# A change to a kernel

A Trainium2 kernel in raw Bass. Each change is traced through the code before it is run; then its result is given, and at the end why.

## The kernel

This version passes the check below. Parts that the changes do not touch are left out, as marked.

~~~python
from contextlib import ExitStack
import concourse.bass as bass
from concourse import mybir
ALU = mybir.AluOpType
ACT = mybir.ActivationFunctionType
F32 = mybir.dt.float32
I32 = mybir.dt.int32
P = 128
CH = 256
TT = CH // P
# ... lines 11 to 16 stand in the diff
F2_STAT = 1
F2_NORM = 27
F1_RES = 34
F2_EVAC = 36
F2_SILU = (41, 44, 47, 50, 53, 55)
MULT = -1
M_STAT = 56
M_NORM = 58
F2_RES = 62
def hybrid_block_kernel(
    nc, x, w_rvk, w_out, decay, first, idx, lut, w_in, conv_w, conv_b, w_x, w_dt, b_dt, a_log, d_skip, w_o, inner, out
):
    N, H = x.shape
    KH = H // P
    NC = N // CH
    SEQ = NC // 2
    E = w_in.shape[1] // 2
    ME = E // P
    S = a_log.shape[2]
    R = w_dt.shape[0]
    KC = conv_w.shape[2]
    IN = inner
    MI = -(-IN // P)
    LAST = IN - (MI - 1) * P
    GU = KH * IN
    WF = 2 * GU + MI * H
    PIECES = WF // DEC
    NP = (MI + 1) // 2
    NE = S * ME // 2
    assert WF == idx.shape[1] and WF % DEC == 0 and PIECES == 2 * NC and R == P and KC == 4
    def least(n):
        return max(n, 0) if isinstance(n, int) else n
    x_t = x.rearrange("(c t p) d -> c p t d", t=TT, p=P)
    out_t = out.rearrange("(c t p) d -> c p t d", t=TT, p=P)
    x1_d = nc.dram_tensor("x1_scratch", (N, H), F32, kind="Internal").ap().rearrange("(c t p) d -> c p t d", t=TT, p=P)
    x2_d = nc.dram_tensor("x2_scratch", (N, H), F32, kind="Internal").ap().rearrange("(c t p) d -> c p t d", t=TT, p=P)
    bc_d = nc.dram_tensor("bc_scratch", (NC, 2, S, CH), F32, kind="Internal").ap()
    with ExitStack() as ctx:
        sem = lambda name: ctx.enter_context(nc.semaphore(name))
        def buf(stack, name, shape, dt=F32):
            return stack.enter_context(nc.sbuf_tensor(name, [P] + shape, dt))
# ... lines 58 to 60 left out
        wd = wffn[:, 2 * GU:WF].rearrange("p (k n) -> p k n", k=MI)
        ident = buf(ctx, "ident", [P])
# ... lines 63 to 88 left out
        with ExitStack() as pa:
# ... lines 90 to 109 left out
            M = buf(pa, "M", [KH, CH])
# ... lines 111 to 117 left out
            trP = pa.enter_context(nc.psum_tensor("trP", [P, KH, CH], F32))
            rvkP = [pa.enter_context(nc.psum_tensor(f"rvkP{s}", [P, KH, CH], F32)) for s in range(2)]
            outP = pa.enter_context(nc.psum_tensor("outP", [P, TT, H], F32))
# ... lines 121 to 131 left out
            def _(sp):
# ... lines 133 to 141 left out
                def store_piece(c, more):
                    for h in range(2):
# ... lines 144 to 147 left out
                        if more:
# ... lines 149 to 178 left out
            def _(pool):
                nc.gpsimd.memset(ident[:], 0.0).then_inc(ident_zero, 1)
                nc.gpsimd.memset(mhalf[:], -0.5).then_inc(const_ready, 1)
                pool.wait_ge(ident_zero, 1)
                nc.gpsimd.affine_select(out=ident[:], in_=ident[:], compare_op=ALU.not_equal, fill=1.0, base=0,
# ... lines 184 to 188 left out
                def step(c, s, front, back):
# ... lines 190 to 192 left out
                    if back:
# ... lines 194 to 202 left out
                        nc.gpsimd.tensor_tensor(M[:], EK[:], vv[s][:], ALU.mult).then_inc(a_kv, 1)
                        pool.wait_ge(a_mix, c + 1)
                        pool.wait_ge(a_kv, c + 1)
                        nc.gpsimd.tensor_tensor(vv[s][:], MB[:], vv[s][:], ALU.mult).then_inc(a_bv, 1)
                        pool.wait_ge(a_pq, 2 * KH * (c + 1))
                        nc.gpsimd.tensor_tensor(Z[:], MA[:], pX[:, :, 0:CH], ALU.mult).then_inc(a_oldp, 1)
# ... lines 209 to 211 left out
                        nc.gpsimd.tensor_tensor(Z[:], Z[:], sg[s][:], ALU.mult).then_inc(a_nsig, 1)
# ... lines 213 to 215 left out
                        nc.gpsimd.tensor_tensor(MB[:], M[:], MA[:], ALU.mult).then_inc(a_nt, 1)
                        pool.wait_ge(a_rec, c + 1)
                        pool.wait_ge(a_out, c)
                        nc.gpsimd.tensor_tensor(yT[:], Z[:], MB[:], ALU.mult).then_inc(a_y, 1)
                steps_a(step, pool)
            @block.scalar
            def _(act):
                act.wait_ge(par_loaded, 80)
                nc.scalar.activation(dec[:], dec[:], ACT.Exp).then_inc(setup_step, 1)
                def step(c, s, front, back):
                    f, sf = c + 1, 1 - s
                    if front:
                        act.wait_ge(a_tr, f + 1)
                        act.wait_ge(a_rvk, 3 * f)
                        nc.scalar.activation(xnT[:], trP[:], ACT.Copy).then_inc(a_xnT, 1)
# ... lines 231 to 248 left out
                    if front:
# ... lines 250 to 252 left out
                        nc.scalar.activation(kk[sf][:], rvkP[sf][:], ACT.Copy).then_inc(a_evac, 1)
                    if back:
                        act.wait_ge(a_den, c + 1)
                        act.wait_ge(a_oldp, c + 1)
                        nc.scalar.activation(MA[:], M[:], ACT.Ln).then_inc(a_ln, 1)
                        act.wait_ge(a_ln, c + 1)
                        nc.scalar.activation(MA[:], MA[:], ACT.Exp, scale=-1.0).then_inc(a_r0, 1)
                    if front:
# ... lines 261 to 265 left out
                        nc.scalar.activation(vv[sf][:], rvkP[sf][:], ACT.Copy).then_inc(a_evac, 1)
                steps_a(step, act)
            @block.tensor
            def _(pe):
                pe.wait_ge(const_ready, 2)
                pe.wait_ge(par_loaded, 80)
                def product(c):
                    pe.wait_ge(a_y, c + 1)
                    pe.wait_ge(a_resid, c)
                    for t in range(TT):
                        for k in range(KH):
                            last = nc.tensor.matmul(outP[:, t, :], yT[:, k, t * P:(t + 1) * P], wo1[:, k, :],
                                                    start=(k == 0), stop=(k == KH - 1))
                    last.then_inc(a_out, 1)
                def step(c, s, front, back):
                    f, sf = c + 1, 1 - s
                    if front:
                        pe.wait_ge(a_xn, TT * (f + 1))
                        pe.wait_ge(a_xnT, f)
                        for k in range(KH):
                            for t in range(TT):
                                last = nc.tensor.transpose(trP[:, k, t * P:(t + 1) * P], xn[:, t, k * P:(k + 1) * P], ident[:])
                        last.then_inc(a_tr, 1)
                    if back and not (isinstance(c, int) and c == 0):
                        product(c - 1)
                    if front:
                        pe.wait_ge(a_xnT, f + 1)
                        for g, part in enumerate((2, 0, 1)):
                            pe.wait_ge(a_evac, least(3 * f + g - 1))
                            for m in range(KH):
                                for k in range(KH):
                                    last = nc.tensor.matmul(rvkP[(sf + g) % 2][:, m, :], wr[:, k, part * H + m * P:part * H + (m + 1) * P],
                                                            xnT[:, k, :], start=(k == 0), stop=(k == KH - 1))
                            last.then_inc(a_rvk, 1)
# ... lines 300 to 302 left out
            def _(dve):
# ... lines 304 to 312 left out
                V.tensor_scalar(dec[:], dec[:], -1.0, None, ALU.mult).then_inc(setup_step, 1)
                lutI = lutS[:].bitcast(I32).rearrange("p (a b) -> p a b", b=2)
                V.tensor_tensor(lutX[:], lutI[:, :, 0], lutI[:, :, 1], ALU.bitwise_xor)
                V.tensor_scalar(nfst[:], fst[:], -1.0, None, ALU.mult).then_inc(setup_step, 1)
                dve.wait_ge(setup_step, 4)
                def alone(semaphore, count):
                    dve.wait_ge(semaphore, count)
                    V.memset(tick[:], 0.0)
                def decode(c, h):
# ... lines 322 to 326 left out
                    def pick(dst, b, src, k=0):
                        if k:
                            alone(dec_step, 18 * q + k)
                        return V.copy_predicated(dst[:], bit[b][:], src[:])
# ... lines 331 to 352 left out
                def resid(c):
                    dve.wait_ge(a_out, c + 1)
                    dve.wait_ge(xr_loaded, 16 * (c + 1))
                    V.tensor_tensor(XR[:], outP[:], XR[:], ALU.add).then_inc(a_resid, 1)
# ... lines 357 to 366 left out
                def norm(g, s):
                    dve.wait_ge(a_rstd, g + 1)
                    dve.wait_ge(a_tr, g)
                    for t in range(TT):
                        V.tensor_scalar(xn[:, t, :], X[s][:, t, :], mv[:, t, 0:1], rstd[:, t:t + 1],
                                        ALU.subtract, ALU.mult).then_inc(a_xn, 1)
                def step(c, s, front, back):
# ... lines 374 to 381 left out
                    if back:
# ... lines 383 to 385 left out
                        V.tensor_scalar(oX[:, :, 0:1], oX[:, :, CH:CH + 1], keep[:, bass.ds(c, 1)], floor[:, bass.ds(c, 1)],
                                        ALU.mult, ALU.add).then_inc(a_carry, 1)
                        V.tensor_scalar(pX[:, :, 0:1], pX[:, :, CH:CH + 1], keep[:, bass.ds(c, 1)], None, ALU.mult).then_inc(a_carry, 1)
                        V.tensor_scalar(qX[:, :, 0:1], qX[:, :, CH:CH + 1], keep[:, bass.ds(c, 1)], None, ALU.mult).then_inc(a_carry, 1)
# ... lines 390 to 398 left out
                        for m in range(KH):
                            V.tensor_tensor_scan(pX[:, m, 1:CH + 1], EO[:, m, :], M[:, m, :], pX[:, m, 0:1], ALU.mult, ALU.add).then_inc(a_pq, 1)
                            V.tensor_tensor_scan(qX[:, m, 1:CH + 1], EO[:, m, :], EK[:, m, :], qX[:, m, 0:1], ALU.mult, ALU.add).then_inc(a_pq, 1)
                        dve.wait_ge(a_mix, c + 1)
                        dve.wait_ge(a_pq, 2 * KH * (c + 1))
                        V.tensor_tensor(M[:], MA[:], qX[:, :, 0:CH], ALU.mult).then_inc(a_old, 1)
                        dve.wait_ge(a_old, c + 1)
                        V.tensor_tensor(M[:], M[:], MB[:], ALU.add).then_inc(a_den, 1)
                        if not (isinstance(c, int) and c == 0):
                            resid(c - 1)
                        more = front and not (isinstance(c, int) and c == NC - 2)
                        if more:
# ... lines 411 to 413 left out
                        if more:
                            norm(c + 2, s)
                        dve.wait_ge(a_nt, c + 1)
                        V.scalar_tensor_tensor(MB[:], MB[:], 2.0, MA[:], ALU.subtract, ALU.mult, reverse0=True).then_inc(a_rec, 1)
                steps_a(step, dve)
                resid(NC - 1)
        win = buf(ctx, "win", [KH, 2 * E])
        wx = buf(ctx, "wx", [ME, R + 2 * S])
        wdt = buf(ctx, "wdt", [E])
        wo = buf(ctx, "wo", [ME, H])
        cw = buf(ctx, "cw", [ME, KC])
        cb = buf(ctx, "cb", [ME])
        bdt = buf(ctx, "bdt", [ME])
        dsk = buf(ctx, "dsk", [ME])
        A = buf(ctx, "A", [ME, S])
        XM = buf(ctx, "XM", [TT, H])
        X3 = buf(ctx, "X3", [TT, H])
        nrm = buf(ctx, "nrm", [TT, H])
        nT = buf(ctx, "nT", [KH, CH])
        hT = buf(ctx, "hT", [MI, CH])
        U = buf(ctx, "U", [ME, CH])
        delta = buf(ctx, "delta", [ME, CH])
        yacc = buf(ctx, "yacc", [ME, CH])
        sgm = buf(ctx, "sgm", [ME, CH])
        bcS = buf(ctx, "bcS", [CH])
        dtl = buf(ctx, "dtl", [CH])
        xext = [buf(ctx, f"xext{s}", [2, CH + KC - 1]) for s in range(2)]
        cc = buf(ctx, "cc", [ME, KC - 1])
        hc = buf(ctx, "hc", [S, ME])
# ... lines 443 to 445 left out
        W = [ctx.enter_context(nc.psum_tensor(f"W{s}", [P, 4, CH], F32)) for s in range(2)]
        D = ctx.enter_context(nc.psum_tensor("D", [P, ME, CH], F32))
# ... lines 448 to 453 left out
        n_tr, n_T = sem("n_tr"), sem("n_T")
        f_gu, f_silu, f_h, f_out, f_res = sem("f_gu"), sem("f_silu"), sem("f_h"), sem("f_out"), sem("f_res")
        m_x, m_ext, m_tap, m_in, m_conv, m_cc = sem("m_x"), sem("m_ext"), sem("m_tap"), sem("m_in"), sem("m_conv"), sem("m_cc")
        m_u, m_skip, m_g, m_sg, m_bc, m_bcS = sem("m_u"), sem("m_skip"), sem("m_g"), sem("m_sg"), sem("m_bc"), sem("m_bcS")
        m_dt, m_dtl, m_dp, m_abs, m_relu = sem("m_dt"), sem("m_dtl"), sem("m_dp"), sem("m_abs"), sem("m_relu")
        m_exp, m_ln, m_delta, m_du = sem("m_exp"), sem("m_ln"), sem("m_delta"), sem("m_du")
        s_dA, s_dBu, s_scan, s_hc = sem("s_dA"), sem("s_dBu"), sem("s_scan"), sem("s_hc")
        s_prod, s_hC, s_acc = sem("s_prod"), sem("s_hC"), sem("s_acc")
        m_y, m_out, m_res = sem("m_y"), sem("m_out"), sem("m_res")
        def early(i):
            return ("F1", 1) if isinstance(i, int) and i == 0 else ("F1", i + 2)
        def late(i):
            return ("F1", 2) if isinstance(i, int) and i == 0 else ("F2", i - 1)
        norms, ffns, loads = [("F1", 0), ("M", 0)], [("F1", 0)], [("x1", 0)]
        for i in range(NC):
            norms += [early(i)] * (i + 2 < NC) + [late(i)] + [("M", i + 1)] * (i + 1 < NC)
            ffns += [early(i)] * (i + 2 < NC) + [late(i)]
            loads += [("x1", i + 2)] * (i + 2 < NC) + [("x2", i + 1)] * (0 < i < NC - 1)
        norms, ffns = norms + [("F2", NC - 1)], ffns + [("F2", NC - 1)]
        def number(order, kind, chunk):
            if isinstance(chunk, int):
                return order.index((kind, chunk))
            lo = {"F1": 3, "F2": 0, "M": 2, "x1": 3, "x2": 2}[kind]
            at = [order.index((kind, n)) for n in range(lo, lo + NC - 3)]
            step = at[1] - at[0]
            assert at == list(range(at[0], at[-1] + 1, step))
            return chunk * step + (at[0] - lo * step)
        norm_no = lambda kind, chunk: number(norms, kind, chunk)
        ffn_no = lambda kind, chunk: number(ffns, kind, chunk)
        load_no = lambda kind, chunk: number(loads, kind, chunk)
        def steps_b(step, eng):
            step(0, False, True, True)
            with eng.Fori(1, NC - 2) as i:
                step(i, True, True, True)
            step(NC - 2, True, False, True)
            step(NC - 1, True, False, False)
        def places(f1):
            if f1:
# ... lines 492 to 497 stand in the diff
            @block.sync
            def _(sp):
                sp.dma_start(XM[:], x1_d[0]).then_inc(xm_loaded, 16)
                for t, d in ((A, a_log), (cw, conv_w), (cb, conv_b), (bdt, b_dt), (dsk, d_skip)):
                    sp.dma_start(t[:], d).then_inc(small_loaded, 16)
                sp.dma_start(X3[:], x1_d[1]).then_inc(x3_loaded, 16)
                sp.dma_start(win[:], w_in.rearrange("(k p) n -> p k n", p=P)).then_inc(wts_loaded, 16)
                sp.dma_start(wx[:], w_x.rearrange("(k p) n -> p k n", p=P)).then_inc(wts_loaded, 16)
                sp.dma_start(wdt[:], w_dt).then_inc(wts_loaded, 16)
                sp.dma_start(wo[:], w_o.rearrange("(k p) n -> p k n", p=P)).then_inc(wts_loaded, 16)
                def keep_x2(i, rows_):
                    sp.wait_ge(f_res, ffn_no("F1", i) + 1)
                    sp.wait_ge(small_loaded, 80)
                    sp.dma_start(x2_d[i], rows_[:]).then_inc(x2_stored, 16)
                def load_x2(i, stored):
                    sp.wait_ge(x2_stored, 16 * stored)
                    sp.wait_ge(small_loaded, 80)
                    sp.dma_start(XM[:], x2_d[i]).then_inc(xm_loaded, 16)
                def step(i, back, f1, more):
                    if f1:
                        sp.wait_ge(n_done, TT * (norm_no("M", i) + 1))
                        sp.wait_ge(small_loaded, 80)
                        sp.dma_start(XM[:], x1_d[i + 2]).then_inc(xm_loaded, 16)
                    elif more:
                        sp.wait_ge(n_done, TT * (norm_no("M", i) + 1))
                        load_x2(i + 1, NC)
                    sp.wait_ge(m_bcS, i + 1)
                    sp.wait_ge(small_loaded, 80)
                    sp.dma_start(bc_d[i].rearrange("a n t -> (a n) t"), bcS[0:2 * S, :]).then_inc(bc_stored, 16)
                    sp.wait_ge(bc_stored, 16 * (i + 1))
                    sp.wait_ge(small_loaded, 80)
                    for n in range(S):
# ... lines 530 to 533 left out
                        if n == 10 and f1:
                            if back:
                                keep_x2(i + 2, XM)
                            else:
                                keep_x2(1, X3)
                        if n == 12 and f1 and back:
                            load_x2(i + 1, i + 3)
                    if not back:
                        keep_x2(2, XM)
                        sp.wait_ge(n_done, TT * (norm_no("M", 1) + 1))
                        sp.wait_ge(x2_stored, 16 * 3)
                    if back:
                        sp.wait_ge(f_res, ffn_no("F2", i - 1) + 1)
                        sp.wait_ge(small_loaded, 80)
                        sp.dma_start(out_t[i - 1], X3[:]).then_inc(out_stored, 16)
                        sp.wait_ge(out_stored, 16 * i)
                        sp.wait_ge(small_loaded, 80)
                    sp.dma_start(X3[:], x2_d[i]).then_inc(x3_loaded, 16)
                keep_x2(0, XM)
                sp.wait_ge(x2_stored, 16)
                steps_b(step, sp)
                sp.wait_ge(f_res, ffn_no("F2", NC - 1) + 1)
                sp.dma_start(out_t[NC - 1], X3[:]).then_inc(out_stored, 16)
                sp.wait_ge(out_stored, 16 * NC)
            @block.gpsimd
            def _(pool):
                def root(L):
                    pool.wait_ge(n_veps, L + 1)
                    pool.wait_ge(n_done, TT * L)
                    nc.gpsimd.tensor_tensor(rstd[:], veps[:], mhalf[:], ALU.pow).then_inc(n_rstd, 1)
                def step(i, back, f1, more):
                    at = places(f1)
                    if f1:
                        root(norm_no(*early(i)))
                    def outer(e):
                        n, j = divmod(e, 4)
                        slot = n % 3
                        if j == 0:
                            pool.wait_ge(bc_loaded[slot], 16 * ((6 if slot == 0 else 5) * i + n // 3 + 1))
                        if e < 4:
                            pool.wait_ge(m_du, 4 * i + e + 1)
                        else:
                            pool.wait_ge(s_scan, 2 * NE * i + 2 * (e - 3))
                        nc.gpsimd.tensor_tensor(dBu[e % 4][:], U[:, 2 * j:2 * j + 2, :], BC[slot][:, 0:1, :].to_broadcast([P, 2, CH]),
                                                ALU.mult).then_inc(s_dBu, 1)
                    def add(e):
                        n, j = divmod(e, 4)
                        r = 3 * n + j
                        pool.wait_ge(s_prod, NE * i + e + 1)
                        if r == 0:
                            pool.wait_ge(m_skip, ME * (i + 1))
                        if r >= 3:
                            pool.wait_ge(s_acc, 3 * S * i + r - 2)
                        y = yacc[:, 2 * j:2 * j + 2, :]
                        nc.gpsimd.tensor_tensor(y, y, prod[r % 2][:], ALU.add).then_inc(s_acc, 1)
                    for e in range(4):
                        outer(e)
                    for e in range(NE):
                        if e + 4 < NE:
                            outer(e + 4)
                        if e % 4 < 3:
                            add(e)
                        if e == F2_STAT:
                            root(norm_no(*late(i)))
                        if more and e == at["m_stat"]:
                            root(norm_no("M", i + 1))
                for L in range(2):
                    root(L)
                steps_b(step, pool)
                root(norm_no("F2", NC - 1))
# ... lines 604 to 613 stand in the diff
                    else:
# ... lines 615 to 628 stand in the diff
                        for h in range(2):
                            m = 2 * q + h
                            N_.activation(U[:, m, :], src[:, a + h, :], ACT.Identity, bias=cb[:, m:m + 1],
                                          scale=cw[:, m, KC - 1:KC]).then_inc(m_tap, 1)
                    for q in range(ME // 2):
# ... lines 634 to 643 stand in the diff
                    for m in range(ME):
                        N_.activation(yacc[:, m, :], U[:, m, :], ACT.Identity, scale=dsk[:, m:m + 1]).then_inc(m_skip, 1)
                    act.wait_ge(s_scan, 2 * NE * i)
                    at = places(f1)
                    for k in range(ME // 2 + 2):
                        if k < 4:
                            act.wait_ge(m_dp, 4 * i + k + 1)
                            for h in range(2):
                                m = 2 * k + h
                                N_.activation(dBu[k][:, h, :], D[:, m, :], ACT.Abs, bias=bdt[:, m:m + 1]).then_inc(m_abs, 1)
                        if 1 <= k < 5:
                            act.wait_ge(m_abs, ME * i + 2 * k)
                            N_.activation(dBu[k - 1][:], dBu[k - 1][:], ACT.Exp, scale=-1.0).then_inc(m_exp, 1)
                        if k >= 2:
                            act.wait_ge(m_exp, 4 * i + k - 1)
                            N_.activation(dBu[k - 2][:], dBu[k - 2][:], ACT.Ln, bias=1.0).then_inc(m_ln, 1)
                    for e in range(NE):
                        n, j = divmod(e, 4)
                        if e >= 4:
                            act.wait_ge(s_prod, NE * i + e - 3)
                        else:
                            act.wait_ge(m_delta, 4 * i + e + 1)
                        for m in (2 * j, 2 * j + 1):
                            N_.activation(D[:, m, :], delta[:, m, :], ACT.Exp, scale=A[:, m, n:n + 1]).then_inc(s_dA, 1)
                        for h in range(2):
# ... lines 669 to 697 stand in the diff
                def chain(dst, terms):
# ... lines 699 to 750 stand in the diff
                        project(i - 1, 0)
# ... lines 752 to 762 stand in the diff
                    for m in range(ME):
                        last = chain(D[:, m, :], [(wdt[:, m * P:(m + 1) * P], dtl[:])])
                        if m % 2:
                            last.then_inc(m_dp, 1)
                    if back:
                        project(i - 1, 1)
                    pe.wait_ge(m_bcS, i + 1)
                    for h in range(2):
# ... lines 771 to 794 stand in the diff
                def alone(semaphore, count):
                    dve.wait_ge(semaphore, count)
                    V.memset(tick[:], 0.0)
                def stats(L, rows_):
                    dve.wait_ge(n_done, TT * L)
                    for t in range(TT):
                        V.bn_stats(bnst[:, t, :], rows_[:, t, :]).then_inc(n_stat, 1)
                    alone(n_stat, TT * (L + 1))
                    for t in range(TT):
                        V.bn_aggr(mv[:, t, :], bnst[:, t, :]).then_inc(n_var, 1)
                    dve.wait_ge(n_var, TT * (L + 1))
                    V.tensor_scalar(veps[:], mv[:, :, 1], EPS, None, ALU.add).then_inc(n_veps, 1)
                def norm(L, rows_):
                    dve.wait_ge(n_rstd, L + 1)
# ... lines 809 to 825 stand in the diff
                    dve.wait_ge(s_prod, NE * (i + 1))
                    dve.wait_ge(m_sg, 2 * (i + 1))
                    for h in range(2):
                        g = sgm[:, 4 * h:4 * h + 4, :]
# ... lines 830 to 836 stand in the diff
                    dve.wait_ge(m_conv, 24 * i + 6 * max(q - 1, 0))
                    dve.wait_ge(m_cc, 4 * i + max(q - 1, 0))
                    V.tensor_copy(x_[:, :, 0:KC - 1], cq).then_inc(m_in, 1)
                    dve.wait_ge(m_tap, ME * i + 2 * q + 2)
                    dve.wait_ge(m_in, 4 * i + q + 1)
                    for k in range(KC - 1):
                        for h in range(2):
                            m = 2 * q + h
                            if k:
                                dve.wait_ge(m_conv, 24 * i + 6 * q + 2 * (k - 1) + h + 1)
                            V.scalar_tensor_tensor(U[:, m, :], x_[:, h, k:k + CH], cw[:, m, k:k + 1], U[:, m, :],
                                                   ALU.mult, ALU.add).then_inc(m_conv, 1)
                    V.tensor_scalar(cq, x_[:, :, CH:CH + KC - 1], keep[:, bass.ds(i + 1, 1)], None, ALU.mult).then_inc(m_cc, 1)
                def step(i, back, f1, more):
                    at = places(f1)
                    for q in range(ME // 2):
                        conv(i, q)
                    if f1:
                        if back:
                            dve.wait_ge(xm_loaded, 16 * (load_no("x1", i + 2) + 1))
                        else:
                            dve.wait_ge(x3_loaded, 16)
                        early_rows = XM if back else X3
                        stats(norm_no(*early(i)), early_rows)
                        dve.wait_ge(n_tr, norm_no("M", i) + 1)
                        norm(norm_no(*early(i)), early_rows)
                    dve.wait_ge(s_dA, 2 * NE * i)
                    for m in range(ME):
                        dve.wait_ge(m_abs, ME * i + m + 2 - m % 2)
                        V.tensor_scalar(delta[:, m, :], D[:, m, :], bdt[:, m:m + 1], 0.0, ALU.add, ALU.max).then_inc(m_relu, 1)
                    for j in range(ME // 2):
                        pair = slice(2 * j, 2 * j + 2)
                        dve.wait_ge(m_ln, 4 * i + j + 1)
                        dve.wait_ge(m_relu, ME * i + 2 * (j + 1))
                        V.tensor_tensor(delta[:, pair, :], delta[:, pair, :], dBu[j][:], ALU.add).then_inc(m_delta, 1)
                        dve.wait_ge(m_skip, ME * (i + 1))
                        dve.wait_ge(m_bc, i + 1)
                        dve.wait_ge(m_delta, 4 * i + j + 1)
                        V.tensor_tensor(U[:, pair, :], U[:, pair, :], delta[:, pair, :], ALU.mult).then_inc(m_du, 1)
                    if back:
                        out_resid(i - 1)
                    def scan(e, m):
# ... lines 879 to 882 left out
                        V.tensor_tensor_scan(D[:, m, :], D[:, m, :], dBu[e % 4][:, m % 2, :], hc[:, n, m:m + 1],
                                             ALU.mult, ALU.add).then_inc(s_scan, 1)
                    def save(e):
                        n, j = divmod(e, 4)
                        dve.wait_ge(s_scan, 2 * NE * i + 2 * e + 2)
                        V.tensor_scalar(hc[:, n, 2 * j:2 * j + 2], D[:, 2 * j:2 * j + 2, CH - 1], keep[:, bass.ds(i + 1, 1)], None,
                                        ALU.mult).then_inc(s_hc, 1)
                    def times_c(e):
# ... lines 891 to 894 left out
                        if j < 3:
                            dve.wait_ge(s_acc, 3 * S * i + max(r - 1, 0))
                            V.tensor_tensor(prod[r % 2][:], h_, c_, ALU.mult).then_inc(s_prod, 1)
                        else:
                            dve.wait_ge(s_hc, NE * i + e + 1)
                            V.tensor_tensor(h_, h_, c_, ALU.mult).then_inc(s_hC, 1)
                    def add(e):
                        dve.wait_ge(m_skip, ME * (i + 1))
                        dve.wait_ge(s_prod, NE * i + e - 3)
                        dve.wait_ge(s_hC, S * i + e // 4 + 1)
                        V.tensor_tensor(yacc[:, 6:8, :], D[:, 6:8, :], yacc[:, 6:8, :], ALU.add).then_inc(s_prod, 1)
                    for e in range(NE + 4):
                        j = e % 4
                        if e < NE:
                            scan(e, 2 * j)
                        if 1 <= e <= NE:
                            save(e - 1)
                        if e < NE:
                            scan(e, 2 * j + 1)
                        if 2 <= e <= NE + 1 and (e - 2) % 4 == 3:
                            add(e - 2)
                        if 1 <= e <= NE:
                            times_c(e - 1)
                        if e == NE + 1:
                            gate_y(i)
                        late_rows = X3 if back else XM
                        if e == F2_STAT:
                            if back:
                                dve.wait_ge(m_res, i)
                            else:
                                dve.wait_ge(xm_loaded, 16 * (load_no("x1", 2) + 1))
                            stats(norm_no(*late(i)), late_rows)
                        if e == at["norm"]:
                            if f1:
                                dve.wait_ge(f_h, NP * (ffn_no(*early(i)) + 1))
                            else:
                                dve.wait_ge(n_tr, norm_no("M", i) + 1)
# ... lines 932 to 944 stand in the diff
                            else:
                                dve.wait_ge(f_res, ffn_no(*early(i)) + 1)
                            stats(norm_no("M", i + 1), XM if back else X3)
                        if more and e == at["m_norm"]:
                            dve.wait_ge(f_h, NP * (ffn_no(*late(i)) + 1))
                            norm(norm_no("M", i + 1), XM if back else X3)
                V.memset(hc[:], 0.0)
                V.memset(cc[:], 0.0).then_inc(b_setup, 1)
                dve.wait_ge(b_setup, 2)
                V.tensor_scalar(A[:], A[:], -1.0, None, ALU.mult).then_inc(b_setup, 1)
                dve.wait_ge(xm_loaded, 16)
# ... lines 956 to 963 stand in the diff
                norm(1, XM)
                steps_b(step, dve)
                out_resid(NC - 1)
                L, F = norm_no("F2", NC - 1), ffn_no("F2", NC - 1)
                dve.wait_ge(m_res, NC)
                dve.wait_ge(f_h, NP * F)
# ... lines 970 to 977 stand in the diff
    import concourse.bacc as bacc
    from concourse.bass_utils import run_bass_kernel_spmd
    ffn, mamba, rwkv = "L0_ffn_", "L0_attn_b_", "L0_attn_a_"
    x = np.asarray(a[rwkv + "x"])
    B, T, H = x.shape
    def columns(v):
        v = np.asarray(v)
        return np.moveaxis(v.reshape((-1, P) + v.shape[1:]), 0, 1)
    gate, up, down = (np.asarray(a[ffn + n]) for n in ("gate_idx", "up_idx", "down_idx"))
    inner = gate.shape[0]
    tiles = -(-inner // P)
    down = np.pad(down.T, ((0, tiles * P - inner), (0, 0)))
    idx = np.concatenate([columns(w).reshape(P, -1) for w in (gate.T, up.T, down)], axis=1)
    arrays = dict(
        x=x.reshape(B * T, H),
        w_rvk=np.asarray(a[rwkv + "W_rvk"]).T,
        w_out=np.asarray(a[rwkv + "W_out"]).T,
        decay=columns(a[rwkv + "time_decay"]),
        first=columns(a[rwkv + "time_first"]),
        idx=idx,
        lut=np.asarray(a[ffn + "lut"]),
        w_in=np.asarray(a[mamba + "in_proj_w"]).T,
        conv_w=columns(np.asarray(a[mamba + "conv_w"])[:, 0]),
        conv_b=columns(a[mamba + "conv_b"]),
        w_x=np.asarray(a[mamba + "x_proj_w"]).T,
        w_dt=np.asarray(a[mamba + "dt_proj_w"]).T,
        b_dt=columns(a[mamba + "dt_proj_b"]),
        a_log=columns(a[mamba + "A_log"]),
        d_skip=columns(a[mamba + "D_param"]),
        w_o=np.asarray(a[mamba + "out_proj_w"]).T,
    )
    arrays = {n: np.ascontiguousarray(v) for n, v in arrays.items()}
    nc = bacc.Bacc("TRN2", target_bir_lowering=False, num_devices=1)
    args = {n: nc.dram_tensor(n, v.shape, mybir.dt.from_np(v.dtype), kind="ExternalInput").ap() for n, v in arrays.items()}
    out = nc.dram_tensor("out", (B * T, H), F32, kind="ExternalOutput").ap()
# ... lines 1013 to 1015 left out
~~~

## The check

Each version is built for the chip and then run in the instruction-level simulator with its race detector on. The run must end, and the outputs must be finite and agree with the reference within bounds. A version can fail by a data race, a semaphore race, a deadlock, NaN or inf, wrong values, a read of memory that it has not written, or a refusal by the build. The simulator fills memory that was never written with NaN and refuses most reads of bytes that still belong to an earlier tile.

## Change 1, to the kernel above

~~~diff
--- before.py
+++ after.py
@@ -11,6 +11,7 @@
 EPS = 1e-5
 FLOOR = -1e38
 DEC = 520
+TURN_AT = 6
 G_SILU = (5, 8)
 F1_EVAC = 9
 F1_SILU = (13, 16, 19, 22, 25, 27)
@@ -492,6 +493,9 @@
                 return dict(norm=F2_NORM, evac=F2_EVAC, silu=F2_SILU, res=F2_RES, m_stat=M_STAT, m_norm=M_NORM, m_evac=NE)
             return dict(norm=F2_STAT + 1, evac=F1_EVAC + 2, silu=[e + 3 for e in F1_SILU], res=F1_RES + 3,
                         m_stat=F1_RES - 6, m_norm=F1_RES - 4, m_evac=F1_RES + 7)
+        SIDE_0, SIDE_EARLY, SIDE_LAST = 0, 1, 1
+        def side_late(f1):
+            return 1 - SIDE_EARLY if f1 else SIDE_EARLY
         def rows(p):
             return [(m, LAST if m == MI - 1 else P) for m in (2 * p, 2 * p + 1) if m < MI]
         with nc.Block() as block:
@@ -604,10 +608,10 @@
             @block.scalar
             def _(act):
                 N_ = nc.scalar
-                def evac(L):
+                def evac(L, side):
                     act.wait_ge(n_tr, L + 1)
-                    N_.activation(nT[:], W[0][:], ACT.Copy).then_inc(n_T, 1)
-                def silu(F, L, p):
+                    N_.activation(nT[:], W[side][:], ACT.Copy).then_inc(n_T, 1)
+                def silu(F, L, p, side):
                     act.wait_ge(f_gu, NP * F + p + 1)
                     if p < 2:
                         act.wait_ge(n_tr, L + 1)
@@ -615,14 +619,14 @@
                         act.wait_ge(f_h, NP * F + p - 1)
                     r = rows(p)
                     w = len(r) * CH
-                    N_.activation(nrm[0:r[0][1], p % 2, 0:w], W[1 - p % 2][0:r[0][1], 0:len(r), :].rearrange("p a t -> p (a t)"),
+                    N_.activation(nrm[0:r[0][1], p % 2, 0:w], W[(side + p) % 2][0:r[0][1], 0:len(r), :].rearrange("p a t -> p (a t)"),
                                   ACT.Silu).then_inc(f_silu, 1)
                 def step(i, back, f1, more):
                     for q in range(ME // 2):
                         act.wait_ge(m_x, 2 * i + q // 2 + 1)
                         act.wait_ge(m_cc, 4 * i + max(q - 1, 0))
                         act.wait_ge(m_conv, 24 * i + 6 * max(q - 1, 0))
-                        src = W[1 - q // 2]
+                        src = W[q // 2]
                         a = 2 * (q % 2)
                         N_.activation(xext[q % 2][:, :, KC - 1:], src[:, a:a + 2, :], ACT.Copy).then_inc(m_ext, 1)
                         act.wait_ge(s_dBu, NE * i)
@@ -634,10 +638,10 @@
                         act.wait_ge(m_conv, 24 * i + 6 * (q + 1))
                         N_.activation(U[:, 2 * q:2 * q + 2, :], U[:, 2 * q:2 * q + 2, :], ACT.Silu).then_inc(m_u, 1)
                     act.wait_ge(m_dt, i + 1)
-                    N_.activation(dtl[:], W[0][:, 0, :], ACT.Copy).then_inc(m_dtl, 1)
+                    N_.activation(dtl[:], W[1][:, 0, :], ACT.Copy).then_inc(m_dtl, 1)
                     act.wait_ge(m_bc, i + 1)
                     act.wait_ge(bc_stored, 16 * i)
-                    N_.activation(bcS[0:2 * S, :], W[0][0:2 * S, 2, :], ACT.Copy).then_inc(m_bcS, 1)
+                    N_.activation(bcS[0:2 * S, :], W[1][0:2 * S, 2, :], ACT.Copy).then_inc(m_bcS, 1)
                     N_.preload_act_table_set("natural_log_exp_and_others")
                     act.wait_ge(m_u, 4 * (i + 1))
                     act.wait_ge(m_y, 2 * i)
@@ -669,29 +673,29 @@
                             if e == G_SILU[h]:
                                 act.wait_ge(m_g, 2 * i + h + 1)
                                 act.wait_ge(m_out, TT * i)
-                                N_.activation(sgm[:, 4 * h:4 * h + 4, :], W[h][:], ACT.Silu).then_inc(m_sg, 1)
+                                N_.activation(sgm[:, 4 * h:4 * h + 4, :], W[1 - h][:], ACT.Silu).then_inc(m_sg, 1)
                         if f1 and e == F1_EVAC:
-                            evac(norm_no(*early(i)))
+                            evac(norm_no(*early(i)), SIDE_EARLY)
                         if e == at["evac"]:
-                            evac(norm_no(*late(i)))
+                            evac(norm_no(*late(i)), side_late(f1))
                         for p in range(NP):
                             if f1 and e == F1_SILU[p]:
-                                silu(ffn_no(*early(i)), norm_no(*early(i)), p)
+                                silu(ffn_no(*early(i)), norm_no(*early(i)), p, SIDE_EARLY)
                             if e == at["silu"][p]:
-                                silu(ffn_no(*late(i)), norm_no(*late(i)), p)
+                                silu(ffn_no(*late(i)), norm_no(*late(i)), p, side_late(f1))
                         if more and e == min(at["m_evac"], NE - 1):
-                            evac(norm_no("M", i + 1))
+                            evac(norm_no("M", i + 1), 1 - side_late(f1))
                 act.wait_ge(small_loaded, 80)
                 N_.activation(A[:], A[:], ACT.Exp).then_inc(b_setup, 1)
-                evac(0)
+                evac(0, SIDE_0)
                 for p in range(NP):
-                    silu(0, 0, p)
-                evac(1)
+                    silu(0, 0, p, SIDE_0)
+                evac(1, 1 - SIDE_0)
                 act.wait_ge(b_setup, 3)
                 steps_b(step, act)
-                evac(norm_no("F2", NC - 1))
+                evac(norm_no("F2", NC - 1), SIDE_LAST)
                 for p in range(NP):
-                    silu(ffn_no("F2", NC - 1), norm_no("F2", NC - 1), p)
+                    silu(ffn_no("F2", NC - 1), norm_no("F2", NC - 1), p, SIDE_LAST)
             @block.tensor
             def _(pe):
                 T_ = nc.tensor
@@ -699,52 +703,51 @@
                     for n, (lhsT, rhs) in enumerate(terms):
                         last = T_.matmul(dst, lhsT, rhs, start=(n == 0), stop=(n == len(terms) - 1))
                     return last
-                def turn(L):
+                def turn(L, side):
                     pe.wait_ge(n_done, TT * (L + 1))
                     for k in range(KH):
                         for t in range(TT):
-                            last = T_.transpose(W[0][:, k, t * P:(t + 1) * P], nrm[:, t, k * P:(k + 1) * P], ident[:])
+                            last = T_.transpose(W[side][:, k, t * P:(t + 1) * P], nrm[:, t, k * P:(k + 1) * P], ident[:])
                     last.then_inc(n_tr, 1)
-                def ffn(F, L):
+                def ffn(F, L, side, free, then=None):
                     for p in range(NP):
-                        Wp = W[1 - p % 2]
-                        if p < 2:
+                        Wp = W[(side + p) % 2]
+                        if p == 0:
                             pe.wait_ge(n_T, L + 1)
-                        else:
+                        elif p == 1 and free:
+                            pe.wait_ge(*free)
+                        elif p > 1:
                             pe.wait_ge(f_h, NP * F + p - 1)
                         for half, wt in ((0, wg), (2, wu)):
                             for m, r in rows(p):
                                 last = chain(Wp[0:r, half + m % 2, :], [(wt[:, k, m * P:m * P + r], nT[:, k, :]) for k in range(KH)])
                         last.then_inc(f_gu, 1)
                     pe.wait_ge(f_h, NP * F + NP - 1)
-                    o = W[1][:].rearrange("p (t a) n -> p t (a n)", t=TT)
-                    for t in range(TT):
-                        for k in range(MI - 1):
-                            T_.matmul(o[:, t, :], hT[:, k, t * P:(t + 1) * P], wd[:, k, :], start=(k == 0), stop=False)
+                    o = W[side][:].rearrange("p (t a) n -> p t (a n)", t=TT)
+                    def down(t, k):
+                        r = LAST if k == MI - 1 else P
+                        return T_.matmul(o[:, t, :], hT[0:r, k, t * P:(t + 1) * P], wd[0:r, k, :], start=(k == 0), stop=(k == MI - 1))
+                    for k in range(MI - 1):
+                        down(0, k)
                     pe.wait_ge(f_h, NP * F + NP)
-                    for t in range(TT):
-                        last = T_.matmul(o[:, t, :], hT[0:LAST, MI - 1, t * P:(t + 1) * P], wd[0:LAST, MI - 1, :], start=False, stop=True)
+                    down(0, MI - 1)
+                    for k in range(MI):
+                        if k == TURN_AT and then is not None:
+                            turn(then, 1 - side)
+                        last = down(1, k)
                     last.then_inc(f_out, 1)
                 def project(i, t):
                     pe.wait_ge(m_y, 2 * (i + 1))
-                    chain(W[1][:].rearrange("p (t a) n -> p t (a n)", t=TT)[:, t, :],
+                    chain(W[0][:].rearrange("p (t a) n -> p t (a n)", t=TT)[:, t, :],
                           [(sgm[:, k, t * P:(t + 1) * P], wo[:, k, :]) for k in range(ME)]).then_inc(m_out, 1)
-                def first_product(i, free0, free1):
-                    pe.wait_ge(*free0)
-                    turn(norm_no("M", i))
-                    pe.wait_ge(*free1)
+                def first_product(i, free, h_free):
                     pe.wait_ge(n_T, norm_no("M", i) + 1)
                     for h in range(2):
+                        if h == h_free:
+                            pe.wait_ge(*free)
                         for m in range(4 * h, 4 * h + 4):
-                            last = chain(W[1 - h][:, m % 4, :], [(win[:, k, m * P:(m + 1) * P], nT[:, k, :]) for k in range(KH)])
+                            last = chain(W[h][:, m % 4, :], [(win[:, k, m * P:(m + 1) * P], nT[:, k, :]) for k in range(KH)])
                         last.then_inc(m_x, 1)
-                def whole_ffn(kind, i, free0, free1):
-                    F, L = ffn_no(kind, i), norm_no(kind, i)
-                    pe.wait_ge(*free0)
-                    turn(L)
-                    pe.wait_ge(*free1)
-                    ffn(F, L)
-                    return (f_h, NP * (F + 1)), (f_res, F + 1)
                 def step(i, back, f1, more):
                     if back:
                         pe.wait_ge(m_tap, ME * i + 4)
@@ -752,11 +755,11 @@
                     for q in range(ME // 2):
                         pe.wait_ge(m_u, 4 * i + q + 1)
                         for k in (2 * q, 2 * q + 1):
-                            dt = T_.matmul(W[0][:, 0, :], wx[:, k, 0:R], U[:, k, :], start=(k == 0), stop=(k == ME - 1))
+                            dt = T_.matmul(W[1][:, 0, :], wx[:, k, 0:R], U[:, k, :], start=(k == 0), stop=(k == ME - 1))
                         if q == ME // 2 - 1:
                             dt.then_inc(m_dt, 1)
                         for k in (2 * q, 2 * q + 1):
-                            bc = T_.matmul(W[0][0:2 * S, 2, :], wx[:, k, R:R + 2 * S], U[:, k, :], start=(k == 0), stop=(k == ME - 1))
+                            bc = T_.matmul(W[1][0:2 * S, 2, :], wx[:, k, R:R + 2 * S], U[:, k, :], start=(k == 0), stop=(k == ME - 1))
                     bc.then_inc(m_bc, 1)
                     pe.wait_ge(s_prod, NE * i)
                     pe.wait_ge(m_dtl, i + 1)
@@ -771,24 +774,34 @@
                         if h == 1:
                             pe.wait_ge(m_res, i)
                         for m in range(4 * h, 4 * h + 4):
-                            last = chain(W[h][:, m % 4, :], [(win[:, k, E + m * P:E + (m + 1) * P], nT[:, k, :]) for k in range(KH)])
+                            last = chain(W[1 - h][:, m % 4, :], [(win[:, k, E + m * P:E + (m + 1) * P], nT[:, k, :]) for k in range(KH)])
                         last.then_inc(m_g, 1)
-                    free = (m_sg, 2 * i + 1), (m_sg, 2 * i + 2)
+                    mamba = norm_no("M", i + 1) if more else None
+                    F, L = ffn_no(*late(i)), norm_no(*late(i))
+                    pe.wait_ge(m_sg, 2 * i + 1)
                     if f1:
-                        free = whole_ffn(*early(i), *free)
-                    free = whole_ffn(*late(i), *free)
+                        E_, L_ = ffn_no(*early(i)), norm_no(*early(i))
+                        turn(L_, SIDE_EARLY)
+                        ffn(E_, L_, SIDE_EARLY, (m_sg, 2 * i + 2), L)
+                        ffn(F, L, 1 - SIDE_EARLY, (f_res, E_ + 1), mamba)
+                    else:
+                        turn(L, SIDE_EARLY)
+                        ffn(F, L, SIDE_EARLY, (m_sg, 2 * i + 2), mamba)
                     if more:
-                        first_product(i + 1, *free)
-                turn(0)
-                ffn(0, 0)
+                        first_product(i + 1, (f_res, F + 1), side_late(f1))
+                turn(0, SIDE_0)
+                ffn(0, 0, SIDE_0, None)
+                turn(1, 1 - SIDE_0)
                 pe.wait_ge(wts_loaded, 64)
-                first_product(0, (f_h, NP), (f_res, 1))
+                first_product(0, (f_res, 1), SIDE_0)
                 steps_b(step, pe)
                 F = ffn_no("F2", NC - 2)
-                pe.wait_ge(f_res, F + 1)
+                pe.wait_ge(f_h, NP * (F + 1))
                 for t in range(TT):
                     project(NC - 1, t)
-                whole_ffn("F2", NC - 1, (f_h, NP * (F + 1)), (m_res, NC))
+                pe.wait_ge(f_res, F + 1)
+                turn(norm_no("F2", NC - 1), SIDE_LAST)
+                ffn(F + 1, norm_no("F2", NC - 1), SIDE_LAST, (m_res, NC))
             @block.vector
             def _(dve):
                 V = nc.vector
@@ -809,17 +822,17 @@
                     for t in range(TT):
                         V.tensor_scalar(nrm[:, t, :], rows_[:, t, :], mv[:, t, 0:1], rstd[:, t:t + 1],
                                         ALU.subtract, ALU.mult).then_inc(n_done, 1)
-                def gated(F, p):
+                def gated(F, p, side):
                     dve.wait_ge(f_silu, NP * F + p + 1)
                     if p == 0:
                         dve.wait_ge(f_out, F)
                     r = rows(p)
                     n, w = r[0][1], len(r)
                     V.tensor_tensor(hT[0:n, 2 * p:2 * p + w, :], nrm[0:n, p % 2, 0:w * CH].rearrange("p (a t) -> p a t", a=w),
-                                    W[1 - p % 2][0:n, 2:2 + w, :], ALU.mult).then_inc(f_h, 1)
-                def resid(ready, count, rows_, done):
+                                    W[(side + p) % 2][0:n, 2:2 + w, :], ALU.mult).then_inc(f_h, 1)
+                def resid(ready, count, rows_, done, side):
                     dve.wait_ge(ready, count)
-                    V.tensor_tensor(rows_[:].rearrange("p t d -> p (t d)"), W[1][:].rearrange("p a n -> p (a n)"),
+                    V.tensor_tensor(rows_[:].rearrange("p t d -> p (t d)"), W[side][:].rearrange("p a n -> p (a n)"),
                                     rows_[:].rearrange("p t d -> p (t d)"), ALU.add).then_inc(done, 1)
                 def gate_y(i):
                     dve.wait_ge(s_acc, 3 * S * (i + 1))
@@ -830,7 +843,7 @@
                         V.tensor_tensor(g, yacc[:, 4 * h:4 * h + 4, :], g, ALU.mult).then_inc(m_y, 1)
                 def out_resid(i):
                     dve.wait_ge(x3_loaded, 16 * (i + 2))
-                    resid(m_out, TT * (i + 1), X3, m_res)
+                    resid(m_out, TT * (i + 1), X3, m_res, 0)
                 def conv(i, q):
                     x_ = xext[q % 2]
                     cq = cc[:, 2 * q:2 * q + 2, :]
@@ -932,13 +945,13 @@
                             norm(norm_no(*late(i)), late_rows)
                         for p in range(NP):
                             if f1 and e == F1_SILU[p] + MULT:
-                                gated(ffn_no(*early(i)), p)
+                                gated(ffn_no(*early(i)), p, SIDE_EARLY)
                             if e == at["silu"][p] + MULT:
-                                gated(ffn_no(*late(i)), p)
+                                gated(ffn_no(*late(i)), p, side_late(f1))
                         if f1 and e == F1_RES:
-                            resid(f_out, ffn_no(*early(i)) + 1, early_rows, f_res)
+                            resid(f_out, ffn_no(*early(i)) + 1, early_rows, f_res, SIDE_EARLY)
                         if e == at["res"]:
-                            resid(f_out, ffn_no(*late(i)) + 1, late_rows, f_res)
+                            resid(f_out, ffn_no(*late(i)) + 1, late_rows, f_res, side_late(f1))
                         if more and e == at["m_stat"]:
                             if back:
                                 dve.wait_ge(xm_loaded, 16 * (load_no("x2", i + 1) + 1))
@@ -956,8 +969,8 @@
                 stats(0, XM)
                 norm(0, XM)
                 for p in range(NP):
-                    gated(0, p)
-                resid(f_out, 1, XM, f_res)
+                    gated(0, p, SIDE_0)
+                resid(f_out, 1, XM, f_res, SIDE_0)
                 dve.wait_ge(f_h, NP)
                 dve.wait_ge(f_res, 1)
                 stats(1, XM)
@@ -970,8 +983,8 @@
                 stats(L, X3)
                 norm(L, X3)
                 for p in range(NP):
-                    gated(F, p)
-                resid(f_out, F + 1, X3, f_res)
+                    gated(F, p, SIDE_LAST)
+                resid(f_out, F + 1, X3, f_res, SIDE_LAST)
     return nc
 def kernel(**a):
     import numpy as np
~~~

### Trace

1. Hunks in order.
- `TURN_AT = 6` is new.
- Sides are named: `SIDE_0, SIDE_EARLY, SIDE_LAST = 0, 1, 1`. `side_late` gives 0 when `f1` holds, else 1.
- ACT: `evac` and `silu` take a side. The conv source becomes `W[q // 2]`, the dt/bc copies read `W[1]`, and the gate silu reads `W[1 - h]`.
- PE: `turn` takes a side. `ffn` alternates from `side`, writes its output to `W[side]`, and may place the next `turn` inside the t=1 down product. `project` writes `W[0]`. `first_product` loses its turn and one wait. `whole_ffn` is gone. dt/bc go to `W[1]`, the gate product to `W[1 - h]`.
- DVE: `gated` and `resid` take a side, and `out_resid` uses 0.

2. Sizes. `F1_SILU` has six entries, so NP = 6. A W row holds 4·256·4 = 4096 bytes, two banks: columns 0–1 and 2–3. `o[:, t, :]` is 512 fp32 (KH = 4, H = 512), one bank per t. `WF = 8*IN + 512*MI` must equal 520·PIECES. IN = 1376 with MI = 11 gives 16640 = 520·32, so NC = 16 and LAST = 96 fit the asserts.

3. Does the down product read unwritten `hT`? PE waits `f_h >= NP*F + 5`, which covers p = 0..4 and tiles 0..9. `down(0, k)` runs k = 0..9. Tile 10 is read only after `pe.wait_ge(f_h, NP * F + NP)`, with `r = LAST` rows, which are the rows p=5 writes. All t=1 products follow that wait.

4. Is `W[side]` free for the down output? Pass p=4 used `W[(side+4)%2] = W[side]`. Its `gated` is counted in the first wait, and `gated` itself waited for the silu. Pass p=5 sits in `W[1-side]`, released by `f_h NP*(F+1)`. That wait precedes the inner `turn(then, 1 - side)`, so the turn overwrites nothing live.

5. Does the inner turn break the open accumulation? `down(1, 0..5)` accumulates in bank 1 of `W[side]`, the transposes write both banks of `W[1-side]`, then k = 6..10 continue. The Trainium skill's PSUM page says that a `first_mm` clears bits only in its own 2 KiB bank on the quadrants written, so the partial sum keeps its bits. The t=0 group is closed and in another bank.

6. Could the inner turn deadlock? It waits for `n_done` before `f_out`, so the norm must precede the resid on DVE.
- `f1`, early FFN: last `gated` at e=26, late norm at 27, early resid at 34.
- `f1`, late FFN: last `gated` at 54, M stats 56, norm 58, resid 62.
- Not `f1`: last `gated` at 29, stats 28, norm 30, resid 37.
Each norm needs only `f_h` and rstd. Pool's `root` at e=56 follows `add(56)`, which needs `s_prod` 57, reached at DVE loop 57, before 58.

7. Do the M stats depend on the delayed `f_out`? For a middle i they wait for XM reloaded at SP n=12. That needs `keep_x2(i+2)`, hence the early `f_res` from e=34, not the late one. At i=0 they wait for the early `f_res`. At NC-2 the load waits for `n_done` of M(i) and old stores. No cycle results.

8. ACT order. Gate silus at e=5 and 8 precede the early evac at 9 (11 without `f1`). The late evac at 36 needs the norm at DVE 27. The M evac at `min(64, 63)` = 63 comes after the e=63 exps that DVE needs, and at 41 in the other case. `first_product` then needs `f_res` from DVE 62 or 37, which does not wait for that evac.

9. Prologue. `turn(0, 0)`, `evac(0, 0)`, FFN 0 with p=0 in W0 and p=1 in W1, output W0. `free` is None for p=1, but W1 has no earlier user in this block. `turn(1, 1)` writes W1 after `f_h` 6 and `evac(1, 1)` reads it. `first_product` waits `n_T` 2, then `f_res` 1 before h=0 in W0. W1 for h=1 is released by `n_T`.

10. Middle step, conv part. The x halves are in W0 and W1, and ACT reads `W[q // 2]`. `project(i-1, 0)` writes W0 after `m_tap ME*i + 4`, so q=0 and q=1 are read. Does the first dt matmul overwrite W1 while q=2, 3 are read? It waits for `m_u 4*i + 1`. ACT issues `m_u` in its second q loop, after every tap of the first, and ACT is strict FIFO. W1 is therefore released. dt in column 0 and bc in column 2 lie in different banks. The copies read the same columns of W1.

11. Gate product. h=0 writes W1 after `m_dtl` and `m_bcS`; h=1 writes W0 after `m_res i`, so `out_resid(i-1)` has read W0. `turn(L_, 1)` follows `m_sg 2*i+1`, the silu of W1. Early p=1 writes W0 after `m_sg 2*i+2`.

12. Late FFN with `f1`: the inner turn wrote W0 and evac reads side 0. p=0 writes W0 after `n_T`; p=1 writes W1 after `(f_res, E_ + 1)`, the early output being in W1. Its output is W0, the M turn W1, and evac reads `1 - side_late(True)` = 1. `first_product` has `h_free` 0 and waits `f_res` before W0. At NC-2 the output is W1, M is turned into W0, evac side is 0 and `h_free` is 1.

13. Shared SBUF. `nT` is rewritten only after `n_tr`, whose transposes follow all earlier `nT` matmuls; the skill's TensorE page says matmuls complete in program order. `nrm` is rewritten by norms after `f_h` of the full FFN or `n_tr` of M, and both remain in DVE. `hT` is rewritten after `f_out`, still on the last down product.

14. Tail. Step NC-1 leaves its output in W1. `project(NC-1)` uses W0 after `f_h NP*(F+1)`. `turn` into W1 waits `f_res F+1`, and `ffn` p=1 waits `(m_res, NC)` for W0. DVE reaches `m_res` NC from `m_out` before its last norm, so no cycle exists. ACT and DVE use side 1.

15. Names and counts. The turn order stays early, late, M(i+1), matching `norms`. `norm_no("M", i + 1)` is formed only when `more` holds, and all sides are Python ints. No call to `whole_ffn` remains. Operands keep their legal shapes and memories.

16. Weighing: no fault was found. The riskiest access is the inner turn into `W[1-side]`, closed by `pe.wait_ge(f_h, NP * F + NP)`, with norm before resid on DVE. The forecast is a pass.

Verdict before the run: it passes the check (chance of passing: 90 in 100).

### Result

The version passed the check.

## Why change 1 passed

A near version deadlocked:

~~~text
DeadlockException: Deadlock detected!
simulate(): machine quiescent with 42 timeline(s) still parked — deadlock:
  core 0 I-2117: parked on SemWait { wait: SyncWait { sync_type: semaphore, id: 169, ant_name: Some("f_res"), wait_mode: sem_ge_imm, wait_value: Some(1), wait_reg: None }, receive_overhead_ns: 0 }
  core 0 I-2503: parked on SemWait { wait: SyncWait { sync_type: semaphore, id: 160, ant_name: Some("n_veps"), wait_mode: sem_ge_imm, wait_value: Some(2), wait_reg: None }, receive_overhead_ns: 8 }
[cut]
~~~

From that version to this one:

~~~diff
--- before.py
+++ after.py
@@ -791,5 +791,6 @@
                         first_product(i + 1, (f_res, F + 1), side_late(f1))
                 turn(0, SIDE_0)
-                ffn(0, 0, SIDE_0, None, 1)
+                ffn(0, 0, SIDE_0, None)
+                turn(1, 1 - SIDE_0)
                 pe.wait_ge(wts_loaded, 64)
                 first_product(0, (f_res, 1), SIDE_0)
~~~

The easiest place to break is the point where `turn(then, 1 - side)` was moved in front of a FFN's `f_out`. Inside `ffn`, that is safe only if the norm for `then` does not need the same FFN's residual.

In the prologue it does need it. DVE runs `resid(f_out, 1, XM, f_res, SIDE_0)`, then `dve.wait_ge(f_res, 1)`, `stats(1, XM)` and `norm(1, XM)`. The passing version calls `ffn(0, 0, SIDE_0, None)` and only then `turn(1, 1 - SIDE_0)`, so `f_out` rises first.

The near version passed `1` as `then`. PE would stop in `turn` at `n_done` 4 before the last t=1 matmul increments `f_out`. DVE would wait for `f_out` 1, so `stats(1, XM)` never runs.

The message fits. The wait for `n_veps` 2 matches Pool's `root(1)`. The wait for `f_res` 1 is likely SP's `keep_x2(0, XM)`, since the message names no engine and is cut.

In the loop the inner turn is safe. DVE issues the late norm at 27 before the early residual at 34, and the M norm at 58 before the late residual at 62 (30 before 37 without `f1`).

The rule comes from the code's waits and each engine's issue order; the message confirms the stall.

The trace in hindsight. The forecast was right. Step 6 decided it: it tested the inner turn for a cycle with `f_out` and closed the loop cases with 27 before 34, 58 before 62 and 30 before 37, all correct on recount. Step 7 rightly separated the M statistics from the delayed late residual.

Step 9 is incomplete: it checks bank release in the prologue but not that `stats(1, XM)` waits for `f_res` 1, the dependency that makes the separate `turn(1, 1 - SIDE_0)` necessary.

Step 2 inferred IN = 1376 and NC = 16 from the asserts and left the shapes unprinted. The pass settles the doubts about deadlock and bank reuse for the simulated run only; a chip run is not run.

To carry over. When a transpose is moved ahead of the increment that publishes a product, check at every call, prologue included, that the norm feeding the transpose does not wait for that product's residual.
